# A change to a kernel

A Trainium2 kernel in raw Bass. Each change is traced through the code before it is run; then its result is given, and at the end why.

## The inputs

The reference program's inputs, by name, type and shape:

~~~text
x: float32 [16, 100, 256]
ctx_768: float32 [16, 361, 192]
mask_BxS2_bf1: bool [16, 361]
L0_attn_Wqkv: float32 [768, 256]
L0_attn_bqkv: float32 [768]
L0_attn_Wr: float32 [257, 16]
L0_attn_br: float32 [257]
L0_xattn_W_Q: float32 [256, 256]
L0_xattn_W_K: float32 [192, 256]
L0_xattn_W_V: float32 [192, 256]
L0_xattn_W_O: float32 [256, 256]
L0_xattn_ln_lat_g: float32 [256]
L0_xattn_ln_lat_b: float32 [256]
L0_xattn_ln_in_g: float32 [192]
L0_xattn_ln_in_b: float32 [192]
L0_ffn_U1: float32 [256, 64]
L0_ffn_V1: float32 [64, 1024]
L0_ffn_b1: float32 [1024]
L0_ffn_U2: float32 [1024, 64]
L0_ffn_V2: float32 [64, 256]
L0_ffn_b2: float32 [256]
L1_attn_qkv_w: float32 [768, 256]
L1_attn_qkv_b: float32 [768]
L1_attn_out_w: float32 [256, 256]
L1_attn_out_b: float32 [256]
L1_xattn_Wq: float32 [256, 256]
L1_xattn_Wk: float32 [192, 256]
L1_xattn_Wv: float32 [192, 256]
L1_xattn_Wo: float32 [256, 256]
L1_ffn_router_w: float32 [8, 256]
L1_ffn_router_b: float32 [8]
L1_ffn_w_up: float32 [8, 512, 256]
L1_ffn_w_down: float32 [8, 256, 512]
L1_ffn_shared_w_up: float32 [1, 512, 256]
L1_ffn_shared_w_down: float32 [1, 256, 512]
~~~

## The kernel

This version passes the check below. Parts that the changes do not touch are left out, as marked.

~~~python
from contextlib import ExitStack
import concourse.bass as bass
from concourse import mybir
from concourse.alu_op_type import AluOpType as ALU
ACT = mybir.ActivationFunctionType
AX = mybir.AxisListType.X
F32, BF16, U8 = mybir.dt.float32, mybir.dt.bfloat16, mybir.dt.uint8
F32R = mybir.dt.float32r
B, T, D = 16, 100, 256
S, DC = 361, 192
G = 4
GT = G * T
C = D // 128
CK = DC // 2
JT = [(0, 128), (128, 128), (256, S - 256)]
FF, RANK = 1024, 64
E, F = 8, 512
NE = E + 1
FC = F // 128
# ... lines 20 to 23 left out
EPS = 1e-5
PIECES = [0, 0, 1, 0, 2, 1]
WPIECES = [0, 1, 0, 2, 0, 1]
NSTACK = 16 * len(PIECES)
# ... lines 28 to 35 stand in the diff
    "ps": dict(S0=4, C1=12, S3=12, C4=12, M5=1),
    "pv": dict(S0=16, C1=8, S3=16, C4=16),
}
DEPTH = {"pa": 2, "pb": 2, "pk0": 1, "pk1": 1, "po": 1, "ps": 1}
def nth(ring, phase, i):
    before = 0
    for name, uses in USES[ring].items():
        if name == phase:
            assert i < uses, (ring, phase, i)
            return before + i + 1
        before += uses
    raise KeyError(phase)
# ... lines 48 to 80 left out
        self.p, self.relative, self.steps, self.last, self.then = phase, relative, steps, last, then
class Cross:
    keys, tiles, relative, last = S, JT, False, {}
# ... lines 84 to 86 left out
CROSS1 = Cross("C1", "P1", 8, float(32 ** -0.5), False, 1, C1_STEPS)
CROSS4 = Cross("C4", "P4", 16, 0.25, True, 2, C4_STEPS)
SELF0, SELF3 = Self("S0", True, S0_STEPS, S0_LAST, CROSS1), Self("S3", False, S3_STEPS, S3_LAST, CROSS4)
# ... lines 90 to 94 left out
        elif name in ("stats", "cz", "q"):
            found += [(name, i, L, b + 2)] if b + 2 < G else []
        elif name in ("out", "norm"):
# ... lines 98 to 106 left out
def decoder(nc, a, out):
    with ExitStack() as ctx:
        def sb(name, shape, dt=F32):
            return ctx.enter_context(nc.sbuf_tensor(name, shape, dt))
# ... lines 111 to 114 left out
        def sem(name):
            return ctx.enter_context(nc.semaphore(name))
# ... lines 117 to 119 left out
        wq = {1: sb("wq1", [128, C, D]), 4: sb("wq4", [128, C, D])}
# ... lines 121 to 142 left out
        experts, experts_r = sb_both("experts", [128, WSLOTS, 2048])
        x = sb("x", [T, G, D])
        z = sb("z", [T, G, D])
        xT = sb("xT", [128, C, GT])
        qT = sb("qT", [128, C, GT])
        kT = sb("kT", [128, C, GT])
        kTb = sb("kTb", [128, C, GT], BF16)
        v16 = sb("v16", [T, G, 16, 32])
        qbd, qbd_r = sb_both("qbd", [128, 2, 16 * T])
# ... lines 152 to 154 left out
        pT = sb("pT", [128, 3, 3, 4 * T])
# ... lines 156 to 165 left out
        union, union_r = sb_both("union", [128, UNION // 4])
        def region(start, parts, shape, dt):
            size, n = (2 if dt == BF16 else 4), 1
            for s in shape:
                n *= s
            assert start % 4 == 0 and start + n * size <= UNION
            v = (union_r if dt == F32R else union)[0:parts, start // 4:(start + n * size) // 4]
            if dt == BF16:
                v = v.bitcast(dt)
            if len(shape) > 1:
                names = "abcd"[:len(shape)]
                v = v.rearrange(f"p ({' '.join(names)}) -> p {' '.join(names)}",
                                **{k: s for k, s in zip(names, shape)})
            return v
        pos = region(0, T, [16 * G, T], F32)
        qstack = region(25600, NSTACK + 3, [16, GT], BF16)
        s0 = region(38400, T, [2, 16, T], F32)
        k_rest = region(0, 128, [C, S], F32)
# ... lines 184 to 189 stand in the diff
        cT = region(20960, CK, [2, 2, S], F32)
        cx = region(26736, 128, [2, 3, DC], F32)
        rowbias = region(31344, T, [2, S], F32)
        colbias = region(34232, 128, [2, 4], F32)
        hid = region(34304, 128, [8, GT], F32)
        ptok = region(0, 128, [GT], F32)
        qtok = region(1600, 128, [GT], F32)
        comb = region(0, T, [12, G, E], F32)
        ctop = region(1536, 128, [GT], F32)
        yT = region(3200, 128, [C, GT], F32)
        wh_slots = [region(6400, 128, [2, 1024], F32R), region(14592, 128, [2, 1024], F32R),
                    qbd_r[:].rearrange("p s n -> p (s n)")[:, 0:2048].rearrange("p (a n) -> p a n", a=2)]
        x_parts = region(22784, 128, [2, C, GT], F32R)
        hid_hi = region(40704, 128, [4, GT], F32R)
        hid_lo = region(34304, 128, [4, GT], F32R)
# ... lines 205 to 210 stand in the diff
                 for r, n in DEPTH.items()}
        def bank(ring, n):
            return banks[ring][(n - 1) % DEPTH[ring]]
        w_const, w_self0, w_cross1 = sem("w_const"), sem("w_self0"), sem("w_cross1")
        w_ffn, w_self3, w_cross4, w_router = sem("w_ffn"), sem("w_self3"), sem("w_cross4"), sem("w_router")
        made = sem("made")
        x_in, y_out = sem("x_in"), sem("y_out")
        group_sems = []
        def gsem(name):
            s = sem(name)
            group_sems.append(s)
            return s
        full = {r: gsem(f"{r}_full") for r in DEPTH}
        done = {r: gsem(f"{r}_done") for r in DEPTH}
        pv_done = gsem("pv_done")
        cx_in = [gsem("cx_in0"), gsem("cx_in1")]
        cT_in = [gsem("cT_in0"), gsem("cT_in1")]
        pieces_out, qstack_in = gsem("pieces_out"), gsem("qstack_in")
        half_in = [gsem(f"half_in{i}") for i in range(2 * WSLOTS)]
        down_used = gsem("down_used")
        half_hi, half_lo = gsem("half_hi"), gsem("half_lo")
        x_hi, x_lo = gsem("x_hi"), gsem("x_lo")
# ... lines 233 to 238 stand in the diff
        q4_in = [gsem("q4_in0"), gsem("q4_in1")]
        kTb_made = gsem("kTb_made")
        qbdb_made = gsem("qbdb_made")
        qbd_made = gsem("qbd_made")
        dshift_made = gsem("dshift_made")
        var_made = gsem("var_made")
        rstd_made = gsem("rstd_made")
        ln_done = gsem("ln_done")
        z_made = gsem("z_made")
        cz_made = gsem("cz_made")
        bias_made = gsem("bias_made")
        gated = gsem("gated")
        logit_made, exp_made = gsem("logit_made"), gsem("exp_made")
        comb_made = gsem("comb_made")
        vx_ones = gsem("vx_ones")
        dve_step, pool_step = gsem("dve_step"), gsem("pool_step")
        LN = {"S0": 0, "C1": 4, "F2": 8, "S3": 12, "C4": 16, "M5": 20}
        asked = [("S0", 0), ("z", 0), ("cx", 0), ("S0", 1), ("z", 1), ("cx", 1), ("S0", 2), ("z", 2), ("S0", 3), ("z", 3)]
        asked += [("cx", 2), ("cx", 3)] + [("C1", b) for b in range(G)]
# ... lines 258 to 264 stand in the diff
            return {"S0": 0, "C1": 16, "S3": 24, "C4": 40}[L.p] + b * L.hgs + hg
        s0_fills = [("content", 0), ("content", 1), ("content", 2), ("rows", 0), ("rows", 1)]
        for u in range(4 * G):
            s0_fills += [("content", u + 3)] if u + 3 < 4 * G else []
            s0_fills += [("rows", u + 2)] if u + 2 < 4 * G else []
        def pa_content(b, hg):
            return nth("pa", "S0", 7 + s0_fills.index(("content", 4 * b + hg)))
        def pa_max(L, b, i):
            if L.p == "S0":
                return nth("pa", "S0", 7 + s0_fills.index(("rows", 4 * b + i)))
            return nth("pa", L.p, b * (4 if L.p == "S3" else L.heads) + i)
# ... lines 276 to 281 stand in the diff
            e = k // 2
            if k % 2:
                engine.wait_ge(down_used, e + 1)
            else:
                engine.wait_ge(full["pb"], nth("pb", "M5", e * FC + FC - 1))
        def half_parts(k):
            return wh_slots[k // 2 % WSLOTS][:, k % 2, :], experts_r[:, k // 2 % WSLOTS, k % 2 * 1024:(k % 2 + 1) * 1024]
        def kv_fill(L, b, ring, i):
# ... lines 290 to 296 stand in the diff
                sync.dma_start(z[:], a["x"][0:G].rearrange("b t d -> t b d")).then_inc(x_in, 16)
                sync.dma_start(ident[:], a["ident"]).then_inc(w_const, 16)
                sync.dma_start(wqkv[0][:], a["wqkv0"]).then_inc(w_self0, 16)
                sync.dma_start(bqk[0][:], a["bqk0"]).then_inc(w_self0, 16)
                sync.dma_start(bv[0][:], a["bv0"].partition_broadcast(T)).then_inc(w_self0, 16)
                sync.dma_start(union[0:NSTACK + 3, 0:NR], a["wr_stack"]).then_inc(w_const, 16)
                sync.dma_start(union[0:NSTACK + 3, 300:303], a["w_pick"]).then_inc(w_const, 16)
# ... lines 304 to 306 left out
            def _(act):
# ... lines 308 to 322 left out
                act.dma_start(colmask[0:S - 256, 2, :], a["maskT"][256:S, :]).then_inc(w_cross4, 16)
# ... lines 324 to 328 left out
            def _(dve):
# ... lines 330 to 345 left out
                nc.vector.tensor_copy(hb, w).then_inc(made, 1)
                dve.wait_ge(made, 7)
                nc.vector.tensor_tensor(r, w, hb, ALU.subtract).then_inc(made, 1)
                dve.wait_ge(made, 8)
                nc.vector.tensor_copy(mb, r).then_inc(made, 1)
                dve.wait_ge(made, 9)
                nc.vector.tensor_tensor(r2, r, mb, ALU.subtract).then_inc(made, 1)
                dve.wait_ge(made, 10)
                nc.vector.tensor_copy(lb, r2).then_inc(made, 1)
                dve.wait_ge(made, 11)
                nc.vector.tensor_scalar(r, hb, pick[:, 0:1], None, ALU.mult).then_inc(made, 1)
                dve.wait_ge(made, 12)
                nc.vector.scalar_tensor_tensor(out=r2, in0=mb, scalar=pick[:, 1:2], in1=r, op0=ALU.mult, op1=ALU.add).then_inc(made, 1)
                dve.wait_ge(made, 13)
                nc.vector.scalar_tensor_tensor(out=wstack[:], in0=lb, scalar=pick[:, 2:3], in1=r2, op0=ALU.mult, op1=ALU.add).then_inc(made, 1)
                dve.wait_ge(made, 14)
        with nc.Fori(0, B // G, 1) as g:
            with nc.Block() as block:
                @block.sync
                def _(sync):
                    def load_cT(b):
                        src = a["ctxT"][bass.ds(g * G + b, 1)].rearrange("a d s -> (a d) s")
                        sync.dma_start(cT[:, b % 2, :, :], src.rearrange("(k p) s -> p k s", p=CK)).then_inc(cT_in[b % 2], 16)
                    sync.wait_ge(pieces_made, 1)
                    sync.dma_start(qp_dram.rearrange("s (c p) t -> p s c t", p=128), pieces[:]).then_inc(pieces_out, 16)
# ... lines 371 to 376 stand in the diff
                        else:
                            sync.wait_ge(full["pk1"], kv_fill(CROSS1, b - 2, "pk1", 0))
                            sync.wait_ge(full["pk0"], kv_fill(CROSS1, b - 2, "pk0", 0))
                        src = a["ctx"][bass.ds(g * G + b, 1)].rearrange("a s d -> (a s) d")
                        sync.dma_start(cx[:, b % 2, 0:2, :], src[0:256, :].rearrange("(j p) d -> p j d", p=128)).then_inc(cx_in[b % 2], 16)
                        sync.dma_start(cx[0:S - 256, b % 2, 2, :], src[256:S, :]).then_inc(cx_in[b % 2], 16)
                    sync.wait_ge(full["pk0"], nth("pk0", "X1", 0))
                    sync.wait_ge(full["pk1"], nth("pk1", "X1", 0))
                    sync.dma_start(z[:], a["x"][bass.ds((g + 1) % (B // G) * G, G)].rearrange("b t d -> t b d")).then_inc(x_in, 16)
                    for b in range(2):
                        sync.wait_ge(full["pk1"], kv_fill(CROSS1, b + 2, "pk1", USES["pk1"]["P1"] - 1))
                        load_cT(b)
                    for b in range(G):
                        sync.wait_ge(k_split, 2 * b + 2)
                        sync.dma_start(kp_dram[b % 2, 0].rearrange("(c p) k -> p c k", p=128), kxTb[:, b % 2, :, 0:S]).then_inc(k_out, 16)
# ... lines 392 to 394 left out
                        if b > 1:
                            sync.wait_ge(full["pb"], pb_exp(CROSS4, b - 2, 3, 2))
                        for s, piece in enumerate(WPIECES):
                            sync.dma_start(k4stack[16 * s:16 * s + 16, b % 2, :, 0:S], kp_dram[b % 2, piece].rearrange("(h d) k -> d h k", d=16)).then_inc(k4_in[b % 2], 16)
                        if b == 0:
                            sync.wait_ge(pieces_made, 2)
                            sync.wait_ge(qstack_in, 16 * len(PIECES))
                            sync.dma_start(qp_dram.rearrange("s (c p) t -> p s c t", p=128), pieces[:]).then_inc(pieces_out, 16)
                            sync.wait_ge(pieces_out, 32)
                            for part, (t0, t1) in enumerate(((0, T), (T, GT))):
                                for s, piece in enumerate(PIECES):
                                    sync.dma_start(q4stack[16 * s:16 * s + 16, :, t0:t1], qp_dram[piece].rearrange("(h d) t -> d h t", d=16)[:, :, t0:t1]).then_inc(q4_in[part], 16)
# ... lines 407 to 419 left out
                def _(pe):
                    mm = nc.tensor.matmul
                    def claim(ring, n):
                        if n > DEPTH[ring]:
                            pe.wait_ge(done[ring], n - DEPTH[ring])
                        return bank(ring, n)
# ... lines 426 to 437 left out
                    def project_T(ring, n, w, col):
                        p = claim(ring, n)
                        for k in range(C):
                            last = mm(p[:, 0:GT], w[:, k, col:col + 128], xT[:, k, :], start=(k == 0), stop=(k == C - 1))
                        last.then_inc(full[ring], 1)
# ... lines 443 to 450 left out
                    def positions():
                        pe.wait_ge(qstack_in, 16 * len(PIECES))
                        pe.wait_ge(pool_step, 1)
                        for k in range(13):
                            ring = "pa" if k % 2 == 0 else "pb"
# ... lines 456 to 462 left out
                    def turn(L, b):
                        s = b % 2
                        pe.wait_ge(cz_made, b + 1)
                        for c, ring in enumerate(("pk0", "pk1")):
# ... lines 467 to 470 left out
                            last.then_inc(full[ring], 1)
# ... lines 472 to 487 left out
                    def values(L, b, i):
                        wv_l = wv[1] if L is CROSS1 else wv[4]
                        n = kv_fill(L, b, "pk1", (1 if L is CROSS1 else 0) + i)
                        p = claim("pk1", n)
                        j0, J = JT[i]
                        for k in range(2):
                            last = mm(p[0:J, 0:D], cT[:, b % 2, k, j0:j0 + J], wv_l[:, k, :], start=(k == 0), stop=(k == 1))
                        last.then_inc(full["pk1"], 1)
# ... lines 496 to 504 stand in the diff
                            pe.wait_ge(done["pa"], pa_content(b, hg))
                            p = claim("pa", pa_max(L, b, hg))
                            for h in range(4):
                                last = nc.tensor.transpose(p[0:T, h * T:(h + 1) * T], s0[:, s, 4 * hg + h, :], ident[0:T, 0:T])
# ... lines 509 to 527 left out
                    def exp_scores(L, b, hg, j):
                        s, d = b % 2, hg_of(L, b, hg)
                        if L in (CROSS1, SELF3):
                            pe.wait_ge(qbd_made, QBD[L.p] + b + 1)
# ... lines 532 to 586 left out
                    def epilogue(L, li, b, part):
                        per = 1 if L.relative else 3
# ... lines 589 to 609 left out
                    def steps_beside(L, li, b, hg, slot):
                        for name, i, M, bb in beside(L, b, hg, slot):
# ... lines 612 to 619 left out
                            elif name == "rows":
                                rows(M, bb, i)
                            elif name == "head":
                                head(M, bb, i)
                            elif name == "out":
# ... lines 625 to 631 stand in the diff
                            if isinstance(L, Self):
                                rows(L, 0, hg)
                            else:
                                for h in range(4 * hg, 4 * hg + 4):
# ... lines 636 to 651 left out
                    pe.wait_ge(made, 14)
                    transpose_x("X0", z, x_in, [(g + 1) * 16] * G)
                    wait_xT("X0")
                    self_project(0, SELF0)
                    positions()
                    pe.wait_ge(w_cross1, 96)
                    attention(SELF0, 0)
# ... lines 659 to 665 stand in the diff
                    wait_xT("X2")
                    project_T("pk0", nth("pk0", "F2", 0), u1, 0)
                    pe.wait_ge(done["pk0"], nth("pk0", "F2", 0))
                    NF = FF // 128
                    n_po = nth("po", "F2", 0)
                    for i in range(NF + LAG):
                        if i < NF:
                            n = nth("pb", "F2", i)
                            mm(claim("pb", n)[:, 0:GT], v1[:, i * 128:(i + 1) * 128], ptok, start=True, stop=True).then_inc(full["pb"], 1)
                        if i >= LAG:
# ... lines 676 to 678 left out
                            pe.wait_ge(done["pb"], nth("pb", "F2", f))
# ... lines 680 to 682 left out
                    for b in range(G):
                        p = claim("pa", nth("pa", "F2", b))
                        mm(p[0:T, 0:D], qtok[:, b * T:(b + 1) * T], v2[:], start=True, stop=True).then_inc(full["pa"], 1)
                    pe.wait_ge(w_self3, 96)
                    transpose_x("X3", x, ln_done, [LN["F2"] + b + 1 for b in range(G)])
                    wait_xT("X3")
                    self_project(3, SELF3)
                    attention(SELF3, 3)
# ... lines 691 to 697 stand in the diff
                    wait_xT("X5")
                    n = nth("ps", "M5", 0)
                    p = claim("ps", n)
                    for b in range(G):
                        for k in range(C):
                            last = mm(p[0:T, b * E:(b + 1) * E], xT[:, k, b * T:(b + 1) * T], rw[:, k, :], start=(k == 0), stop=(k == C - 1))
# ... lines 704 to 706 left out
                    chunks = NE * FC
                    for i in range(chunks + LAG):
# ... lines 709 to 733 left out
                        if i == FC:
# ... lines 735 to 739 left out
                            pe.wait_ge(done["pk0"], nth("pk0", "M5", 0))
                        if i % FC == 0 and 0 < i < chunks:
# ... lines 742 to 744 left out
                            else:
                                pe.wait_ge(done["pk1"], nth("pk1", "X5", 0))
                            mm(bank("pk1", 1)[:, 0:GT], sele[:, e, :], ctop, start=True, stop=True).then_inc(full["pk1"], 1)
                    for i in range(C):
                        pe.wait_ge(done["pa"], nth("pa", "M5", i))
# ... lines 750 to 755 left out
                def _(act):
                    fn = nc.scalar.activation
                    def copy_xT(ph):
                        n = nth("pk0", ph, 0)
                        act.wait_ge(full["pk0"], n)
# ... lines 761 to 769 stand in the diff
                            act.wait_ge(full["pk0"], n)
                            dst = (qT if i < C else kT)[:, i % C, :]
                            fn(dst, bank("pk0", n)[:, 0:GT], ACT.Identity, bias=bqk[li][:, i:i + 1]).then_inc(done["pk0"], 1)
                    def steps_beside(L, b, hg, slot):
                        for name, i, M, bb in beside(L, b, hg, slot):
                            if name == "turn":
                                n = kv_fill(M, bb, "pk0", 0)
                                act.wait_ge(full["pk0"], n)
                                fn(cT[:, bb % 2, 0, :], bank("pk0", n)[0:CK, 0:S], ACT.Identity, bias=in_gb[:, 2:3], scale=in_gb[:, 0:1]).then_inc(done["pk0"], 1)
                            elif name == "keys" and M is CROSS4:
# ... lines 780 to 783 left out
                                fn(kxTb[:, bb % 2, i, 0:S], bank("pk0", n)[:, 0:S], ACT.Copy).then_inc(k_high, 1)
                            elif name == "split":
                                act.wait_ge(done["pk0"], kv_fill(M, bb, "pk0", i))
                                fn(k_low[:, 0, i, :], k_rest[:, i, :], ACT.Copy).then_inc(k_mid, 1)
                            elif name == "keys":
                                n = kv_fill(M, bb, "pk0", (1 if M is CROSS1 else 0) + i)
                                act.wait_ge(full["pk0"], n)
                                fn(kxT[:, bb % 2, i, :], bank("pk0", n)[:, 0:S], ACT.Copy).then_inc(done["pk0"], 1)
                    def attention(L):
                        for u in range(G * L.hgs):
# ... lines 794 to 797 left out
                            for j, (j0, J) in enumerate(L.tiles):
                                n = pb_exp(L, b, hg, j)
                                act.wait_ge(full["pb"], n)
                                src, dst = bank("pb", n)[0:J, 0:4 * T], pT[0:J, d % 3, j, :]
# ... lines 802 to 816 left out
                    def half_high(k):
                        if k >= 2 * WSLOTS:
                            wait_half_used(act, k - 2 * WSLOTS)
                        act.wait_ge(half_in[k % (2 * WSLOTS)], 16 * (k // (2 * WSLOTS) + 1))
                        fn(half_parts(k)[0], half(k), ACT.Copy).then_inc(half_hi, 1)
# ... lines 822 to 824 left out
                    for k in range(1, 13, 2):
                        n = nth("pb", "S0", k // 2)
                        act.wait_ge(full["pb"], n)
                        fn(pos[:, :, 8 * k:8 * k + 8], bank("pb", n)[0:T, :].rearrange("p (i m) -> p m i", i=8), ACT.Copy).then_inc(done["pb"], 1)
# ... lines 829 to 832 left out
                    fn(xT[:, 0, :], bank("pk0", n)[:, 0:GT], ACT.Identity, bias=lat_gb[:, 2:3], scale=lat_gb[:, 0:1]).then_inc(done["pk0"], 1)
# ... lines 834 to 839 left out
                    fn(ptok, bank("pk0", n)[:, 0:GT], ACT.Copy).then_inc(done["pk0"], 1)
                    for i in range(FF // 128):
                        n = nth("pb", "F2", i)
                        act.wait_ge(full["pb"], n)
                        fn(hid[:, i, :], bank("pb", n)[:, 0:GT], ACT.Gelu_apprx_tanh, bias=b1c[:, i:i + 1]).then_inc(done["pb"], 1)
                    act.wait_ge(full["po"], 1)
                    fn(qtok, bank("po", 1)[:, 0:GT], ACT.Identity, bias=one64[:]).then_inc(done["po"], 1)
                    copy_xT("X3")
                    act.wait_ge(w_self3, 96)
                    self_project(3, SELF3)
                    attention(SELF3)
# ... lines 851 to 860 stand in the diff
                            if i == FC + 1:
                                n = nth("pk0", "M5", 0)
                                act.wait_ge(full["pk0"], n)
                                fn(ctop[0:E, :], bank("pk0", n)[0:E, 0:GT], ACT.Copy).then_inc(done["pk0"], 1)
                            n = nth("pb", "M5", i)
                            act.wait_ge(full["pb"], n)
                            fn(hid[:, i % 4, :], bank("pb", n)[:, 0:GT], ACT.Silu).then_inc(done["pb"], 1)
                        if i > 0:
                            if i - 1 < FC:
                                act.wait_ge(done["pb"], nth("pb", "M5", i - 1))
                            else:
                                act.wait_ge(gated, i - FC)
                            fn(hid_hi[:, (i - 1) % 4, :], hid[:, (i - 1) % 4, :], ACT.Copy).then_inc(hid_hi_made, 1)
# ... lines 874 to 878 left out
                def _(pool):
                    steps = [0]
                    def block_diagonal(L, b):
                        per = L.heads // C
                        m = mask16 if per == 8 else mask32
                        for c in range(C):
                            dst = qbd[:, b % 2, c * per * T:(c + 1) * per * T].rearrange("p (h t) -> p h t", h=per)
                            q = qT[:, c, b * T:(b + 1) * T].unsqueeze(1).broadcast_to([128, per, T])
                            ins = nc.gpsimd.tensor_tensor(dst, q, m[:].unsqueeze(2).broadcast_to([128, per, T]), ALU.mult)
                        ins.then_inc(qbd_made, 1)
                    def diagonal_shifts(L, b, hg):
# ... lines 890 to 893 left out
                        pool.wait_ge(done["pa"], pa_max(L, b, 4 * hg + 3 if isinstance(L, Cross) else hg))
                        dst = dshift[:, d % 4, :].rearrange("p (h t) -> p h t", h=4)
                        i3 = ident[0:T, 0:T].unsqueeze(1).broadcast_to([T, 4, T])
                        m = shift[:, b % 2, 4 * hg:4 * hg + 4].unsqueeze(2).broadcast_to([T, 4, T])
                        nc.gpsimd.tensor_tensor(dst, i3, m, ALU.mult).then_inc(dshift_made, 1)
# ... lines 899 to 903 left out
                    def inverse_std(what, b):
                        r = ASK[(what, b)]
                        P, n = (128, 3) if what == "cx" else (T, 1)
                        pool.wait_ge(var_made, r + 1)
                        nc.gpsimd.tensor_scalar(vare[0:P, r % 4, 0:n], mv[0:P, r % 4, 0:n, 1], EPS, None, ALU.add).then_inc(pool_step, 1)
                        steps[0] += 1
                        pool.wait_ge(pool_step, steps[0])
# ... lines 911 to 923 stand in the diff
                                inverse_std("z", b - 2)
                            if L is SELF0 and hg == 1 and b >= 2:
                                inverse_std("cx", b - 2)
                            if L.hgs == 4 and b > 0 and hg == L.hgs - 1:
                                inverse_std(ph, b - 1)
                            if u + L.lead < G * L.hgs:
                                diagonal_shifts(L, (u + L.lead) // L.hgs, (u + L.lead) % L.hgs)
                            if L is CROSS1 and hg == 0 and b + 2 < G:
# ... lines 932 to 940 stand in the diff
                                block_diagonal(L, b + 1)
                        if L is not SELF0:
                            inverse_std(ph, G - 1)
                    pool.memset(qstack[NSTACK:NSTACK + 3], 1.0).then_inc(pool_step, 1)
# ... lines 945 to 951 left out
                    pool.wait_ge(pv_done, hg_of(CROSS1, G - 1, 1) + 1)
# ... lines 953 to 957 left out
                    for k in range(2 * NE):
                        pool.wait_ge(half_hi, k + 1)
                        nc.gpsimd.tensor_tensor(half_parts(k)[1], half(k), half_parts(k)[0].bitcast(F32), ALU.subtract).then_inc(half_lo, 1)
# ... lines 961 to 963 left out
                def _(dve):
                    v = nc.vector
                    steps = [0]
                    def then(ins):
                        ins.then_inc(dve_step, 1)
                        steps[0] += 1
                        dve.wait_ge(dve_step, steps[0])
                    def copy_xT(ph):
                        n = nth("pk1", ph, 0)
                        dve.wait_ge(full["pk1"], n)
                        v.tensor_copy(xT[:, 1, :], bank("pk1", n)[:, 0:GT]).then_inc(done["pk1"], 1)
                    def moments(src, what, b):
                        r = ASK[(what, b)]
                        then(v.bn_stats(bn6[0:T, r % 4, :], src))
                        v.bn_aggr(mv[0:T, r % 4, 0, :], bn6[0:T, r % 4, :]).then_inc(var_made, 1)
                    def normalised(dst, src, what, b, signal):
# ... lines 980 to 991 stand in the diff
                            then(ins)
                        else:
                            ins.then_inc(done[ring], 1)
                            dve.wait_ge(done[ring], ring_n)
                    def sums_and_norms(ph, first):
                        for b in range(G + 1):
                            if b < G:
                                n = nth("pa", ph, first + b)
                                if b > 1:
                                    dve.wait_ge(ln_done, LN[ph] + b - 1)
# ... lines 1002 to 1010 left out
                            v.tensor_tensor(v16[:, b, :, 0:16], bank("pk1", n)[0:T, 0:D].rearrange("p (h d) -> p h d", h=16),
                                            bv[li][:].rearrange("p (h d) -> p h d", h=16), ALU.add).then_inc(done["pk1"], 1)
# ... lines 1013 to 1030 left out
                    def turned(L, b):
                        n = kv_fill(L, b, "pk1", 0)
                        dve.wait_ge(full["pk1"], n)
                        v.tensor_scalar(cT[:, b % 2, 1, :], bank("pk1", n)[0:CK, 0:S], in_gb[:, 1:2], in_gb[:, 3:4], ALU.mult, ALU.add).then_inc(done["pk1"], 1)
                    def values(L, b, i):
# ... lines 1036 to 1038 left out
                        src = bank("pk1", n)[0:J, 0:D]
# ... lines 1040 to 1045 left out
                    def keys_bf16(L, b):
                        dve.wait_ge(done["pk0"], kv_fill(L, b, "pk0", USES["pk0"][L.pre] - 1))
                        v.tensor_copy(kxTb[:, b % 2, :, 0:S], kxT[:, b % 2, :, :]).then_inc(kTb_made, 1)
                    def mask_bias(b, batch):
                        row = rowmask[:, bass.ds(batch * S, S)]
                        v.tensor_scalar(rowbias[:, b % 2, :], row, 1.0, BIG, ALU.subtract, ALU.mult).then_inc(bias_made, 1)
# ... lines 1052 to 1063 stand in the diff
                    def content(b, hg):
                        n = pa_content(b, hg)
                        dve.wait_ge(full["pa"], n)
                        v.scalar_tensor_tensor(
                            out=s0[:, b % 2, 4 * hg:4 * hg + 4, :], in0=bank("pa", n)[0:T, 0:4 * T].rearrange("p (h t) -> p h t", h=4), scalar=SELF0.scale,
# ... lines 1069 to 1073 left out
                    def row_maxima(L, b, hg):
# ... lines 1075 to 1078 left out
                        v.tensor_reduce(shift[:, b % 2, 4 * hg:4 * hg + 4], bank("pa", n)[0:T, 0:4 * T].rearrange("p (h t) -> p h t", h=4), AX, ALU.max).then_inc(done["pa"], 1)
                    def head_maxima(L, b, h):
# ... lines 1081 to 1086 left out
                        src, dst = bank("pa", n)[0:T, 0:S], shift[:, b % 2, h:h + 1]
                        if L.masked:
                            v.tensor_tensor_reduce(masked[:, h % 2, :], src, rowbias[:, b % 2, :], 1.0, -3.4e38, ALU.add, ALU.max, dst).then_inc(done["pa"], 1)
                        else:
                            v.tensor_reduce(dst, src, AX, ALU.max).then_inc(done["pa"], 1)
                    def epilogue(L, b, part):
                        per = 1 if L.relative else 3
# ... lines 1094 to 1123 left out
                    def steps_beside(L, b, hg, slot):
                        for name, i, M, bb in beside(L, b, hg, slot):
                            if name == "turn":
                                turned(M, bb)
                            elif name == "keys" and M is CROSS4:
                                dve.wait_ge(k_high, 2 * bb + i + 1)
                                n = kv_fill(M, bb, "pk0", i)
                                v.tensor_tensor(k_rest[:, i, :], bank("pk0", n)[:, 0:S], kxTb[:, bb % 2, i, 0:S], ALU.subtract).then_inc(done["pk0"], 1)
                            elif name == "split":
                                dve.wait_ge(k_mid, 2 * bb + i + 1)
                                v.tensor_tensor(k_low[:, 1, i, :], k_rest[:, i, :], k_low[:, 0, i, :], ALU.subtract).then_inc(k_split, 1)
# ... lines 1135 to 1148 left out
                            elif name == "q":
                                dve.wait_ge(full["pa"], pa_max(M, bb - 2, (4 if isinstance(M, Self) else M.heads) - 1))
# ... lines 1151 to 1153 left out
                                    dve.wait_ge(done["pb"], pb_exp(M, bb - 2, M.hgs - 1, 2))
                                mask_bias(bb, g * G + bb)
                            elif name == "out":
                                epilogue(M, bb, i)
# ... lines 1158 to 1164 stand in the diff
                                content(0, hg)
                        for hg in range(L.lead):
                            if isinstance(L, Self):
                                row_maxima(L, 0, hg)
# ... lines 1169 to 1185 left out
                        if L is SELF0:
# ... lines 1187 to 1189 left out
                            dve.wait_ge(ln_done, LN["C1"])
# ... lines 1191 to 1198 left out
                    copy_xT("X0")
                    dve.wait_ge(w_self0, 48)
                    for b in range(G):
                        n = nth("pk1", "S0", b)
                        dve.wait_ge(full["pk1"], n)
# ... lines 1204 to 1210 stand in the diff
                        dve.wait_ge(full["pa"], n)
                        v.tensor_copy(pos[:, :, 8 * k:8 * k + w], bank("pa", n)[0:T, 0:64 * w].rearrange("p (i m) -> p m i", i=w)).then_inc(done["pa"], 1)
                    dve.wait_ge(done["pa"], nth("pa", "S0", 6))
                    dve.wait_ge(done["pb"], nth("pb", "S0", 5))
# ... lines 1215 to 1218 left out
                    v.tensor_scalar(xT[:, 1, :], bank("pk1", n)[:, 0:GT], lat_gb[:, 1:2], lat_gb[:, 3:4], ALU.mult, ALU.add).then_inc(done["pk1"], 1)
# ... lines 1220 to 1224 left out
                    self_values(3, SELF3)
                    dve.wait_ge(done["pk0"], nth("pk0", "S3", 3))
                    v.tensor_copy(kTb[:], kT[:]).then_inc(kTb_made, 1)
                    attention(SELF3)
# ... lines 1229 to 1241 stand in the diff
                    dve.wait_ge(full["ps"], n)
                    dve.wait_ge(w_router, 48)
                    c = [comb[:, i, :, :] for i in range(12)]
                    def over_e(ap):
                        return ap.unsqueeze(2).broadcast_to([T, G, E])
                    v.tensor_tensor(c[0], bank("ps", n)[0:T, 0:G * E].rearrange("p (b e) -> p b e", b=G),
                                    rb[:].unsqueeze(1).broadcast_to([T, G, E]), ALU.add).then_inc(done["ps"], 1)
# ... lines 1249 to 1251 left out
                    v.tensor_tensor(c[1], c[0], over_e(top[:, 0:4]), ALU.subtract).then_inc(logit_made, 1)
# ... lines 1253 to 1275 left out
                            v.tensor_tensor(hid[:, i % 4, :], hid[:, i % 4, :], bank("pk1", 1)[:, 0:GT], ALU.mult).then_inc(gated, 1)
# ... lines 1277 to 1283 left out
                        v.tensor_copy(yT[:, i, :], bank("pa", n)[:, 0:GT]).then_inc(done["pa"], 1)
# ... lines 1285 to 1361 left out
~~~

## The check

Each version is built for the chip and then run in the instruction-level simulator with its race detector on. The run must end, and the outputs must be finite and agree with the reference within bounds. A version can fail by a data race, a semaphore race, a deadlock, NaN or inf, wrong values, a read of memory that it has not written, or a refusal by the build. The simulator fills memory that was never written with NaN and refuses most reads of bytes that still belong to an earlier tile. The race detector takes semaphore waits and drains, with what follows from them, as order. Queue order serves between TensorE's matmuls and transposes, except in the row-tile case below; on another engine it does not order a compute instruction's write after an earlier compute instruction's read, whatever the distance. It also counts as data races, when nothing orders them, two engines on one PSUM bank and 32-partition quadrant, reads included; two matmuls from different row tiles of one tiling mode into one bank and quadrant; and two Pool instructions in which different Q7 cores both read or both write the same 16 partitions, the cores being counted from each operand's start partition. A wait on an engine's compute instruction covers its earlier compute instructions. Most reads of SBUF or PSUM bytes last written under another tensor's name are refused, padding included.

## Change 1, to the kernel above

~~~diff
--- before.py
+++ after.py
@@ -28,8 +28,8 @@
 WSLOTS = 3
 LAG = 3
 USES = {
-    "pk0": dict(X0=1, S0=4, P1=3, X1=1, C1=2 + 9, X2=1, F2=1, X3=1, S3=4, P4=2, X4=1, C4=2 + 6, X5=1, M5=1),
-    "pk1": dict(X0=1, S0=4, P1=4, X1=1, C1=12, X2=1, X3=1, S3=4, P4=3, X4=1, C4=9, X5=1, M5=E),
+    "pk0": dict(X0=1, S0=4, P1=3, X1=1, C1=1 + 9, X2=1, F2=1, X3=1, S3=4, P4=2, X4=1, C4=1 + 6, X5=1, M5=1),
+    "pk1": dict(X0=1, S0=4, P1=4, X1=1, C1=1 + 12, X2=1, X3=1, S3=4, P4=3, X4=1, C4=1 + 9, X5=1, M5=E),
     "pa": dict(S0=7 + 32, C1=32, F2=4, S3=16, C4=64, M5=2 + 4),
     "pb": dict(S0=6 + 16, C1=24, F2=8, S3=16, C4=48, M5=NE * FC),
     "po": dict(S0=4, C1=4, F2=1, S3=4, C4=4),
@@ -184,6 +184,7 @@
         k_low = region(2888, 128, [2, C, S], BF16)
         q4stack = qbd[:].rearrange("p s n -> p (s n)").bitcast(BF16).rearrange("p (h t) -> p h t", h=16)
         k4stack = experts[:].rearrange("p s n -> p (s n)").bitcast(BF16)[:, 0:2 * 16 * (S + 1)].rearrange("p (s h k) -> p s h k", s=2, h=16)
+        k0stack = experts[:].rearrange("p s n -> p (s n)").bitcast(BF16)[:, 0:16 * GT].rearrange("p (h t) -> p h t", h=16)
         kxT = region(0, 128, [2, C, S], F32)
         kxTb = region(5776, 128, [2, C, S + 1], BF16)
         vx = region(8672, 128, [2, 3, 512], F32)
@@ -205,6 +206,8 @@
         masked = sb("masked", [T, 2, S])
         pieces = pT[:, 0].rearrange("p a n -> p (a n)").bitcast(BF16).rearrange("p (s c t) -> p s c t", s=3, c=C)
         rest = pT[:, 1, 0:C, :]
+        k0_pieces = pT[:, 2].rearrange("p a n -> p (a n)").bitcast(BF16).rearrange("p (s c t) -> p s c t", s=3, c=C)
+        k0_dram = nc.dram_tensor("k0_pieces", (3, D, GT), BF16).ap()
         kp_dram = nc.dram_tensor("k_pieces", (2, 3, D, S), BF16).ap()
         qp_dram = nc.dram_tensor("q_pieces", (3, D, GT), BF16).ap()
         banks = {r: [ctx.enter_context(nc.psum_tensor(f"{r}_{i}", [128, 512], F32)) for i in range(n)]
@@ -233,6 +236,9 @@
         hid_hi_made = gsem("hid_hi_made")
         hid_lo_made = gsem("hid_lo_made")
         pieces_made = gsem("pieces_made")
+        q_high, q_mid = gsem("q_high"), gsem("q_mid")
+        q_rest = gsem("q_rest")
+        k0_made, k0_out, k0_in = gsem("k0_made"), gsem("k0_out"), gsem("k0_in")
         k_high, k_mid = gsem("k_high"), gsem("k_mid")
         k_split = gsem("k_split")
         k_out, k4_in = gsem("k_out"), [gsem("k4_in0"), gsem("k4_in1")]
@@ -258,7 +264,7 @@
         for ph in ("F2", "S3", "C4", "M5"):
             asked += [(ph, b) for b in range(G)]
         ASK = {k: i for i, k in enumerate(asked)}
-        QBD = {"S0": 0, "C1": 4, "S3": 8}
+        QBD = {"C1": 0, "S3": 4}
         QBDB = {"C1": 0, "S3": 8, "C4": 16}
         KTB = {"C1": 0, "S3": 4}
         def hg_of(L, b, hg):
@@ -276,6 +282,11 @@
         def pb_exp(L, b, hg, jt):
             n = len(L.tiles)
             return nth("pb", L.p, (6 if L.p == "S0" else 0) + (b * L.hgs + hg) * n + jt)
+        def q_fill(L, c):
+            if isinstance(L, Self):
+                return "pk0", nth("pk0", L.p, c)
+            ring = ("pk0", "pk1")[c]
+            return ring, nth(ring, L.p, 0)
         def half(k):
             return experts[:, k // 2 % WSLOTS, k % 2 * 1024:(k % 2 + 1) * 1024]
         def wait_half_used(engine, k):
@@ -290,7 +301,7 @@
             per = USES[ring][L.pre]
             if b == 0:
                 return nth(ring, L.pre, i)
-            return nth(ring, L.p, (2 if ring == "pk0" else 0) + (b - 1) * per + i)
+            return nth(ring, L.p, 1 + (b - 1) * per + i)
         with nc.Block() as block:
             @block.sync
             def _(sync):
@@ -371,6 +382,11 @@
                     sync.wait_ge(pieces_out, 16)
                     for s, piece in enumerate(PIECES):
                         sync.dma_start(qstack[16 * s:16 * s + 16], qp_dram[piece].rearrange("(h d) t -> d h t", d=16)).then_inc(qstack_in, 16)
+                    sync.wait_ge(k0_made, 1)
+                    sync.dma_start(k0_dram.rearrange("s (c p) t -> p s c t", p=128), k0_pieces[:]).then_inc(k0_out, 16)
+                    sync.wait_ge(k0_out, 16)
+                    for s, piece in enumerate(WPIECES):
+                        sync.dma_start(k0stack[16 * s:16 * s + 16], k0_dram[piece].rearrange("(h d) t -> d h t", d=16)).then_inc(k0_in, 16)
                     for b in range(G):
                         if b < 2:
                             sync.wait_ge(full["pa"], nth("pa", "S0", 6))
@@ -496,9 +512,11 @@
                     def q_chunks(L, h):
                         return min(C, (h + 1) // (L.heads // C) + 1)
                     def content(b, hg):
-                        pe.wait_ge(qbd_made, QBD["S0"] + b + 1)
-                        mm(claim("pa", pa_content(b, hg))[0:T, 0:4 * T], kT[:, hg // 2, b * T:(b + 1) * T], qbd[:, b % 2, hg * 4 * T:(hg + 1) * 4 * T],
-                           start=True, stop=True).then_inc(full["pa"], 1)
+                        p = claim("pa", pa_content(b, hg))
+                        for u in range(4):
+                            h = 4 * hg + u
+                            last = mm(p[0:T, u * T:(u + 1) * T], k0stack[0:NSTACK, h, b * T:(b + 1) * T], qstack[0:NSTACK, h, b * T:(b + 1) * T], start=True, stop=True)
+                        last.then_inc(full["pa"], 1)
                     def rows(L, b, hg):
                         s = b % 2
                         if L.relative:
@@ -625,7 +643,7 @@
                                 epilogue(M, li, bb, i)
                     def attention(L, li):
                         if L.relative:
-                            pe.wait_ge(done["pk0"], nth("pk0", "S0", 3))
+                            pe.wait_ge(k0_in, 16 * len(WPIECES))
                             for hg in range(3):
                                 content(0, hg)
                         for hg in range(L.lead):
@@ -659,7 +677,7 @@
                     transpose_x("X1", z, z_made, [b + 1 for b in range(G)])
                     wait_xT("X1")
                     for i in range(C):
-                        project_T("pk0", nth("pk0", "C1", i), wq[1], 128 * i)
+                        project_T(*q_fill(CROSS1, i), wq[1], 128 * i)
                     attention(CROSS1, 1)
                     pe.wait_ge(w_ffn, 80)
                     transpose_x("X2", x, ln_done, [LN["C1"] + b + 1 for b in range(G)])
@@ -691,7 +709,7 @@
                     transpose_x("X4", x, ln_done, [LN["S3"] + b + 1 for b in range(G)])
                     wait_xT("X4")
                     for i in range(C):
-                        project_T("pk0", nth("pk0", "C4", i), wq[4], 128 * i)
+                        project_T(*q_fill(CROSS4, i), wq[4], 128 * i)
                     attention(CROSS4, 4)
                     pe.wait_ge(w_router, 48)
                     transpose_x("X5", x, ln_done, [LN["C4"] + b + 1 for b in range(G)])
@@ -761,9 +779,14 @@
                         fn(xT[:, 0, :], bank("pk0", n)[:, 0:GT], ACT.Copy).then_inc(done["pk0"], 1)
                     def project_q(L):
                         for c in range(C):
-                            n = nth("pk0", L.p, c)
-                            act.wait_ge(full["pk0"], n)
-                            fn(qT[:, c, :], bank("pk0", n)[:, 0:GT], ACT.Copy).then_inc(done["pk0"], 1)
+                            ring, n = q_fill(L, c)
+                            act.wait_ge(full[ring], n)
+                            if L is CROSS4:
+                                fn(pieces[:, 0, c, :], bank(ring, n)[:, 0:GT], ACT.Copy).then_inc(q_high, 1)
+                            fn(qT[:, c, :], bank(ring, n)[:, 0:GT], ACT.Copy).then_inc(done[ring], 1)
+                        if L is CROSS4:
+                            act.wait_ge(q_rest, 1)
+                            fn(pieces[:, 1], rest[:], ACT.Copy).then_inc(q_mid, 1)
                     def self_project(li, L):
                         for i in range(4):
                             n = nth("pk0", L.p, i)
@@ -851,10 +874,15 @@
                     copy_xT("X4")
                     project_q(CROSS4)
                     attention(CROSS4)
+                    half_high(0)
                     copy_xT("X5")
+                    act.wait_ge(done["pk1"], nth("pk1", "X5", 0))
+                    act.wait_ge(done["pk0"], nth("pk0", "X5", 0))
+                    fn(x_parts[:, 0], xT[:], ACT.Copy).then_inc(x_hi, 1)
+                    half_high(1)
                     act.wait_ge(logit_made, 1)
                     fn(comb[:, 2, :, :].rearrange("p b e -> p (b e)"), comb[:, 1, :, :].rearrange("p b e -> p (b e)"), ACT.Exp).then_inc(exp_made, 1)
-                    for k in range(4):
+                    for k in range(2, 4):
                         half_high(k)
                     for i in range(NE * FC + 1):
                         if i < NE * FC:
@@ -911,13 +939,13 @@
                         nc.gpsimd.tensor_tensor(rstd[0:P, r % 4, 0:n], vare[0:P, r % 4, 0:n], neghalf[0:P, 0:n], ALU.pow).then_inc(rstd_made, 1)
                     def attention(L):
                         ph = L.p
-                        pool.wait_ge(done["pk0"], nth("pk0", ph, C - 1))
-                        if L is not CROSS4:
+                        for c in range(C):
+                            ring, n = q_fill(L, c)
+                            pool.wait_ge(done[ring], n)
+                        if L in (CROSS1, SELF3):
                             block_diagonal(L, 0)
                         for hg in range(L.lead):
                             diagonal_shifts(L, 0, hg)
-                        if L.relative:
-                            block_diagonal(L, 1)
                         for u in range(G * L.hgs):
                             b, hg = divmod(u, L.hgs)
                             if L is SELF0 and hg == 0 and b >= 2:
@@ -932,9 +960,6 @@
                                 inverse_std("cx", b + 2)
                             if L is CROSS1 and b > 0 and hg == L.hgs - 1:
                                 inverse_std(ph, b - 1)
-                            if L.relative and hg == 0 and b + 2 < G:
-                                pool.wait_ge(full["pa"], pa_content(b, 3))
-                                block_diagonal(L, b + 2)
                             if L in (CROSS1, SELF3) and hg == 0 and b + 1 < G:
                                 if b > 0:
                                     pool.wait_ge(full["pb"], pb_exp(L, b - 1, L.hgs - 1, len(L.tiles) - 1))
@@ -980,12 +1005,13 @@
                         r = ASK[(what, b)]
                         dve.wait_ge(rstd_made, r + 1)
                         v.tensor_scalar(dst, src, mv[0:T, r % 4, 0, 0:1], rstd[0:T, r % 4, 0:1], ALU.subtract, ALU.mult).then_inc(signal, 1)
-                    def split_q(L):
-                        dve.wait_ge(done["pk0"], nth("pk0", L.p, C - 1))
-                        then(v.tensor_copy(pieces[:, 0], qT[:]))
-                        then(v.tensor_tensor(rest[:], qT[:], pieces[:, 0], ALU.subtract))
-                        then(v.tensor_copy(pieces[:, 1], rest[:]))
-                        v.tensor_tensor(pieces[:, 2], rest[:], pieces[:, 1], ALU.subtract).then_inc(pieces_made, 1)
+                    def split(src, last_copy, dst, made):
+                        dve.wait_ge(done["pk0"], last_copy)
+                        then(v.tensor_copy(dst[:, 0], src[:]))
+                        then(v.tensor_tensor(rest[:], src[:], dst[:, 0], ALU.subtract))
+                        then(v.tensor_copy(dst[:, 1], rest[:]))
+                        v.tensor_tensor(dst[:, 2], rest[:], dst[:, 1], ALU.subtract).then_inc(made, 1)
+                        dve.wait_ge(made, 1)
                     def add_x(src, b, ring_n=None, ring="ps", residual=None):
                         ins = v.tensor_tensor(y[:, b % 2, :], src, (x if residual is None else residual)[:, b, :], ALU.add)
                         if ring_n is None:
@@ -1052,12 +1078,13 @@
                         for P, j0, j1 in ((128, 0, 2), (S - 256, 2, 3)):
                             col = colmask[0:P, j0:j1, bass.ds(batch, 1)].rearrange("p j a -> p (j a)")
                             v.tensor_scalar(colbias[0:P, b % 2, j0:j1], col, 1.0, BIG * CROSS4.scale, ALU.subtract, ALU.mult).then_inc(bias_made, 1)
-                    def q_bf16(L, b):
+                    def q_bf16(L, b, chunks=range(C)):
                         per = L.heads // C
                         m = mask16 if per == 8 else mask32
-                        for c in range(C):
+                        for c in chunks:
                             if b == 0:
-                                dve.wait_ge(done["pk0"], nth("pk0", L.p, c))
+                                ring, n = q_fill(L, c)
+                                dve.wait_ge(done[ring], n)
                             dst = qbdb[:, b % 2, c * per * T:(c + 1) * per * T].rearrange("p (h t) -> p h t", h=per)
                             q = qT[:, c, b * T:(b + 1) * T].unsqueeze(1).broadcast_to([128, per, T])
                             v.tensor_tensor(dst, q, m[:].unsqueeze(2).broadcast_to([128, per, T]), ALU.mult).then_inc(qbdb_made, 1)
@@ -1158,7 +1185,17 @@
                             elif name == "norm":
                                 normalised(x[:, bb, :], y[:, bb % 2, :], M.p, bb, ln_done)
                     def attention(L):
-                        if not L.relative:
+                        if L is CROSS4:
+                            q_bf16(L, 0, [0])
+                            dve.wait_ge(q_high, C)
+                            for c in range(C):
+                                ring, n = q_fill(L, c)
+                                dve.wait_ge(done[ring], n)
+                            v.tensor_tensor(rest[:], qT[:], pieces[:, 0], ALU.subtract).then_inc(q_rest, 1)
+                            q_bf16(L, 0, [1])
+                            dve.wait_ge(q_mid, 1)
+                            v.tensor_tensor(pieces[:, 2], rest[:], pieces[:, 1], ALU.subtract).then_inc(pieces_made, 1)
+                        elif not L.relative:
                             q_bf16(L, 0)
                         else:
                             for hg in range(3):
@@ -1204,7 +1241,8 @@
                         v.tensor_tensor(v16[:, b, :, 0:16], bank("pk1", n)[0:T, 0:D].rearrange("p (h d) -> p h d", h=16),
                                         bv[0][:].rearrange("p (h d) -> p h d", h=16), ALU.add).then_inc(done["pk1"], 1)
                         if b == 1:
-                            split_q(SELF0)
+                            split(qT, nth("pk0", "S0", C - 1), pieces, pieces_made)
+                    split(kT, nth("pk0", "S0", 3), k0_pieces, k0_made)
                     for k in range(0, 13, 2):
                         n = nth("pa", "S0", k // 2)
                         w = min(8, T - 8 * k)
@@ -1229,13 +1267,11 @@
                     dve.wait_ge(w_cross4, 112)
                     mask_bias(0, g * G)
                     copy_xT("X4")
-                    split_q(CROSS4)
                     attention(CROSS4)
                     copy_xT("X5")
                     dve.wait_ge(done["pk0"], nth("pk0", "X5", 0))
                     dve.wait_ge(done["pk1"], nth("pk1", "X5", 0))
                     dve.wait_ge(pv_done, hg_of(CROSS4, G - 1, 3) + 1)
-                    v.tensor_copy(x_parts[:, 0], xT[:]).then_inc(x_hi, 1)
                     dve.wait_ge(x_hi, 1)
                     v.tensor_tensor(x_parts[:, 1], xT[:], x_parts[:, 0].bitcast(F32), ALU.subtract).then_inc(x_lo, 1)
                     n = nth("ps", "M5", 0)
~~~

### Trace

1. The hunks, in diff order.
   - USES: C1 and C4 each move one fill from pk0 to pk1.
   - `k0stack`: a bf16 view of `experts`.
   - `k0_pieces`: a view of `pT[:, 2]`; `k0_dram` is new.
   - New semaphores `q_high`, `q_mid`, `q_rest`, `k0_made`, `k0_out`, `k0_in`.
   - QBD loses S0; `q_fill` is added; the `kv_fill` offset becomes 1.
   - Sync: k0 pieces go to DRAM, then into `k0stack`.
   - PE `content`: contracts `k0stack` with `qstack`; `attention` waits on `k0_in`; `project_T` goes through `q_fill`.
   - ACT: `project_q` splits CROSS4's q; `half_high` and `x_parts` copies move.
   - Pool: the S0 `block_diagonal` calls go.
   - DVE: `split`, `q_bf16` chunks, the CROSS4 sequence, and removal of the `x_parts` copy.

2. Ring counts. `kv_fill` for b = 1, 2, 3 gives pk0 in C1 the indices 1..3, 4..6 and 7..9, against 10 uses. On pk1 it gives 1..4, 5..8 and 9..12, against 13. C4 gives 1..6 of 7 and 1..9 of 10. Index 0 on each ring is the q fill. Both rings have depth 1, so `claim` waits on `done` of the preceding fill. Increments of `done["pk1"]` by ACT and DVE are therefore serialised. The counts agree.

3. `k0stack` size and owner. 16·400 bf16 is 12800 bytes, inside the 24576 of `experts`. The six DMAs each write 16 partitions, 0..95, and `content` reads `0:NSTACK` = 0:96. PE waits `k0_in` ≥ 16·6 = 96, which is the full total. Every byte read has a writer. The pairs of PIECES and WPIECES are (0,0), (0,1), (1,0), (0,2), (2,0), (1,1), so the product is a sensible split of q·k.

4. `k0_pieces` is 3·2·400 bf16 = 4800 bytes, exactly `pT[:, 2]`. Could ACT's exp of S0 unit 2 (d%3 = 2) overwrite it under the DMA? That exp waits on a `pb` fill that PE issues after `k0_in`. Sync issues those loads only after `pe`'s source chain `sync.wait_ge(k0_out, 16)`. The order is closed. Reuse of `rest` by the second `split` is closed by `dve.wait_ge(made, 1)` at the end of the first.

5. `content` now reads `qstack` in every S0 unit. Formerly the printed reads of S0 content were `kT` and `qbd`, and the stack served positions. Does `qstack` stay intact through S0? Its bytes come from `qstack = region(25600, NSTACK + 3, [16, GT], BF16)`: 16·400·2 = 12800, so 25600..38400 in `union`, partitions 0..98. Neighbours in the same union: `cx = region(26736, 128, [2, 3, DC], F32)` is 2·3·192·4 = 4608 bytes, so 26736..31344. That lies wholly inside `qstack`. At 800 bytes a head, offset 1136..5744 touches heads 1 to 7.

6. When is `cx` written? Sync, after the k0 loads, runs `for b in range(G)` with `if b < 2: sync.wait_ge(full["pa"], nth("pa", "S0", 6))`, and the `else` follows directly. It then issues `sync.dma_start(cx[:, b % 2, 0:2, :], ...)`. `nth("pa", "S0", 6)` is fill 7, the last of the 7 `pa` position fills (k = 12). `pa_content(0, 0)` is `nth("pa", "S0", 7)`, fill 8. The wait thus covers the position matmuls and none of the content matmuls.

7. First trip: b = 0 writes `cx[:, 0]`, bytes 26736..29040, on partitions 0..127 for the first two tiles. That is offset 1136..3440 in `qstack`, heads 1 to 4, of which `content(0, 0)` reads heads 1 to 3 for tokens of batch 0. Head 1 occupies offset 800..1600, with batch 0 in 800..1000; head 2 batch 0 is 1600..1800, inside the written range. So `content(0, 0)` with u = 2 reads bytes that the DMA writes. b = 1 writes 29040..31344, offset 3440..5744, reaching heads 5 and 6 of batch 0, read by `content(0, 1)`.

8. Is there any edge between them? PE's `k0_in` wait precedes content, but the `cx` DMA is issued after the k0 DMAs and nothing on PE waits for it before content. Sync's only wait between the k0 loads and `cx` is fill 7. DMA completion order is no help: the Trainium skill's DMA page states that DMAs through one engine or queue are not ordered except by the completion semaphore. Later batches make it worse: content for b = 1..3 runs during S0, long after the load was issued. S0's cx steps on DVE (`("cx", 0)` and `("cx", 1)` among the S0 requests) consume the loaded `cx` while S0 is under way. So the overlap is between a DMA write and PE reads with no order, and the values in those heads would also become context data.

9. Remaining places. CROSS4's q: ACT writes `pieces[:, 0, c]` after `full[ring]`, which covers SELF3's PE reads of pT; DVE's `rest` follows `q_high` 2 and both `done` waits; ACT's `pieces[:, 1]` follows `q_rest`; DVE's last piece follows `q_mid`. Each has its wait, and no cycle forms: ACT's `q_rest` wait needs only DVE's `q_bf16(L, 0, [0])` and ACT's own copies.

10. Pool: `qbd_made` counts 1..4 in C1 and 5..8 in S3, matching QBD 0 and 4. The early `half_high(0)` writes `wh_slots[0]`, bytes 6400..10496, over `kxTb` and the start of `vx` slot 0. Its input wait is on loads whose guards are left out, so it stays undecided.

11. Weighing. Shapes and operand kinds of the new matmuls look legal (96 partitions from 0, bf16 on both sides, fp32 in PSUM), and no new SBUF tensor is allocated, so a build refusal is not indicated. The `cx` load against `qstack` has no ordering in the printed code and lies in the first group's S0. Wrong values would follow as well, but the race detector should meet the unordered DMA write and PE read first. The forecast is a data race in SBUF between the `cx` DMA and the content matmuls.

Verdict before the run: it fails with a data race (chance of passing: 4 in 100).

### Result

The version produced NaN or inf.

~~~text
NonfiniteError: union has 19 nan elements, 0.19791666666666669%
~~~

## Trying a fix

Steps 5 to 8 found this fault. The message's `union` is the tensor behind `qstack`; 19 NaN at 0.19791666 percent gives 9600 elements, one 96 by 100 operand of `content`. `qstack` needs bytes left alone throughout S0; `qbd`, no longer used there by Pool, offers exactly 12800.

~~~diff
--- before.py
+++ after.py
@@ -179,5 +179,5 @@
             return v
         pos = region(0, T, [16 * G, T], F32)
-        qstack = region(25600, NSTACK + 3, [16, GT], BF16)
+        qstack = qbd[:].rearrange("p s n -> p (s n)").bitcast(BF16).rearrange("p (h t) -> p h t", h=16)[0:NSTACK + 3]
         s0 = region(38400, T, [2, 16, T], F32)
         k_rest = region(0, 128, [C, S], F32)
~~~

The `cx` loads then land in bytes that no S0 matmul reads. Pool's first write to `qbd` in C1 follows the q fills, which PE issues after all S0 content, and the expert slot in `qbd_r` is used only at the end of a trip. `q4stack` already takes the same kind of view. No space is added. What remains is a left-out user of `qbd` in S0, or a hidden fault around the early `half_high(0)`. Chance of passing: 85 in 100.

The patched version passed the check.

The run confirms that with `qstack` in `qbd` every check passes; the patched version was not run on a chip. The patch cures the fault: the loads of `cx` no longer reach the operand, no wait is added, and the split of k and the stacked product stay. It gives up nothing of the change. That no left-out line uses `qbd` in S0 was assumed. Moving `cx` off the stack would be another place to mend, but would need other bytes.

## Why change 1 failed

A buffer must keep its bytes until its last read. Before the change the printed S0 `content` read `kT` and `qbd`, and the stack served the positions, so `sync.wait_ge(full["pa"], nth("pa", "S0", 6))` was enough to protect it from the `cx` load. A chip would be harmed, as the layout shows: context bytes replace query pieces (not run).

The trace in hindsight. Steps 5 to 7 reached the cause. Step 11 went wrong: "the race detector should meet the unordered DMA write and PE read first" was assumed. Step 5 had already set an F32 region over a BF16 stack, and the low half of a finite fp32 value can be a bf16 NaN, in about 1 of 256 if those bits are random. That was never computed.

Step 8's conclusion "a DMA write and PE reads with no order" is too wide, because it looked only for a direct wait. PE's `claim` waits on `done["pa"]`, which DVE increments, and step 8 itself has DVE consuming `cx` during S0. Later content reads can therefore be ordered after the load, and then they are plain reads of wrong bytes. Whether the earliest reads also race, the run does not show.

Step 7 omitted part of head 7 in batch 0: 5600..5744 of its 5600..5800 is overwritten as well. Step 10's early `half_high(0)`, left undecided, stands unchanged in the patched version, which passed.

To carry over. When a change lengthens the life of a buffer in a hand-laid union, compare its bytes and partitions with those of every region that can be written between its own fill and its new last read. Where the overlay is fp32 and the reader bf16, expect NaN patterns as well as a possible race.
